# Row-max transposes moved two score tiles later in the three-bank PSUM ring, with position and wait counts renumbered

A Trainium2 kernel in raw Bass, reviewed for correctness before it was run.

## The reference

~~~python
import numpy as np
import jax
import jax.numpy as jnp
def _softmax(x, axis=-1):
    return jax.nn.softmax(x, axis=axis)
def _gelu(x):
    return jax.nn.gelu(x, approximate=True)
def _silu(x):
    return jax.nn.silu(x)
def _sigmoid(x):
    return jax.nn.sigmoid(x)
def _layernorm(x, axis=-1, eps=1e-05):
    m = jnp.mean(x, axis=axis, keepdims=True)
    v = jnp.var(x, axis=axis, keepdims=True)
    return (x - m) / jnp.sqrt(v + eps)
def _scatter_add(tgt, idx, src, axis=0):
    return tgt.at[idx].add(src)
def _segment_sum(src, seg, n):
    return jax.ops.segment_sum(src, seg, n)
kernel_name = 'mk_xattn_ffn_d1_seqx_r4_b64dce'
def setup_inputs(seed: int=0):
    np.random.seed(seed)
    _w = jnp.asarray
    def _rec_inputs():
        import jax
        import jax.numpy as jnp
        _rk = jax.random.key(seed)
        x = -0.0002928 + 1 * jax.random.normal(jax.random.fold_in(_rk, 1), (8, 512, 256), jnp.float32)
        _lenS = 512 - jax.random.randint(jax.random.fold_in(_rk, 7), (8,), 0, max(1, 512 // 4) + 1, jnp.int32)
        _lenS2 = 512 - jax.random.randint(jax.random.fold_in(_rk, 8), (8,), 0, max(1, 512 // 4) + 1, jnp.int32)
        _ctx_1024P = jax.random.normal(jax.random.fold_in(_rk, 11), (8, 16, 256), jnp.float32)
        _ctx_1024c = jax.random.dirichlet(jax.random.fold_in(_rk, 511), 0.3 * jnp.ones((16,), jnp.float32), (8, 512))
        _ctx_1024t = jnp.einsum('bsk,bkd->bsd', _ctx_1024c, _ctx_1024P)
        _ctx_1024t = _ctx_1024t * jax.lax.rsqrt(jnp.mean(jnp.square(_ctx_1024t)) + 1e-12) * 0.953939
        ctx_1024 = -1.39393e-06 + 0.999914 * (_ctx_1024t + 0.3 * jax.random.normal(jax.random.fold_in(_rk, 611), (8, 512, 256), jnp.float32))
        return (x, ctx_1024)
    x, ctx_1024 = _rec_inputs()
    def _L0_xattn_setup():
        import jax, jax.numpy as jnp
        import numpy as np
        import math
        NUM_HEADS = 16
        SIZE = 256
        HEAD_SIZE = SIZE // NUM_HEADS
        B, S = (2, 512)
        def _split_heads(x):
            b, s, _ = x.shape
            return x.reshape(b, s, NUM_HEADS, HEAD_SIZE).transpose(0, 2, 1, 3)
        key = jax.random.key(seed)
        ks = jax.random.split(key, 11)
        sc = 1.0 / math.sqrt(SIZE)
        inp = {'q': jax.random.normal(ks[0], (B, S, SIZE), dtype=jnp.float32), 'k': jax.random.normal(ks[1], (B, S, SIZE), dtype=jnp.float32), 'v': jax.random.normal(ks[2], (B, S, SIZE), dtype=jnp.float32), 'Wq': jax.random.normal(ks[3], (SIZE, SIZE), dtype=jnp.float32) * sc, 'bq': jax.random.normal(ks[4], (SIZE,), dtype=jnp.float32) * sc, 'Wk': jax.random.normal(ks[5], (SIZE, SIZE), dtype=jnp.float32) * sc, 'bk': jax.random.normal(ks[6], (SIZE,), dtype=jnp.float32) * sc, 'Wv': jax.random.normal(ks[7], (SIZE, SIZE), dtype=jnp.float32) * sc, 'bv': jax.random.normal(ks[8], (SIZE,), dtype=jnp.float32) * sc, 'Wo': jax.random.normal(ks[9], (SIZE, SIZE), dtype=jnp.float32) * sc, 'bo': jax.random.normal(ks[10], (SIZE,), dtype=jnp.float32) * sc}
        return inp
    _L0_xattn_all = _L0_xattn_setup()
    _L0_xattn_in = {k: v for k, v in _L0_xattn_all.items() if k in ('Wq', 'bq', 'Wk', 'bk', 'Wv', 'bv', 'Wo', 'bo')}
    del _L0_xattn_all
    def _L0_ffn_setup():
        import jax, jax.numpy as jnp
        import numpy as np
        NUM_GEMMS = 8
        HIDDEN = 256
        INTER = 1024
        key = jax.random.key(seed)
        k_x, k_w1, k_b1, k_w2, k_b2 = jax.random.split(key, 5)
        x = jax.random.normal(k_x, (8, 512, HIDDEN), dtype=jnp.float32)
        s1 = 1.0 / np.sqrt(HIDDEN)
        s2 = 1.0 / np.sqrt(INTER)
        W1 = jax.random.uniform(k_w1, (NUM_GEMMS, INTER, HIDDEN), jnp.float32, -s1, s1)
        b1 = jax.random.uniform(k_b1, (NUM_GEMMS, INTER), jnp.float32, -s1, s1)
        W2 = jax.random.uniform(k_w2, (NUM_GEMMS, HIDDEN, INTER), jnp.float32, -s2, s2)
        b2 = jax.random.uniform(k_b2, (NUM_GEMMS, HIDDEN), jnp.float32, -s2, s2)
        return {'x': x, 'W1': W1, 'b1': b1, 'W2': W2, 'b2': b2}
    _L0_ffn_all = _L0_ffn_setup()
    _L0_ffn_in = {k: v for k, v in _L0_ffn_all.items() if k in ('W1', 'b1', 'W2', 'b2')}
    del _L0_ffn_all
    return {'x': x, 'ctx_1024': ctx_1024, 'L0_xattn_Wq': _L0_xattn_in['Wq'], 'L0_xattn_bq': _L0_xattn_in['bq'], 'L0_xattn_Wk': _L0_xattn_in['Wk'], 'L0_xattn_bk': _L0_xattn_in['bk'], 'L0_xattn_Wv': _L0_xattn_in['Wv'], 'L0_xattn_bv': _L0_xattn_in['bv'], 'L0_xattn_Wo': _L0_xattn_in['Wo'], 'L0_xattn_bo': _L0_xattn_in['bo'], 'L0_ffn_W1': _L0_ffn_in['W1'], 'L0_ffn_b1': _L0_ffn_in['b1'], 'L0_ffn_W2': _L0_ffn_in['W2'], 'L0_ffn_b2': _L0_ffn_in['b2']}
def reference(x, ctx_1024, L0_xattn_Wq, L0_xattn_bq, L0_xattn_Wk, L0_xattn_bk, L0_xattn_Wv, L0_xattn_bv, L0_xattn_Wo, L0_xattn_bo, L0_ffn_W1, L0_ffn_b1, L0_ffn_W2, L0_ffn_b2):
    import jax
    import jax.numpy as jnp
    def _L0_xattn_ref(q, k, v, Wq, bq, Wk, bk, Wv, bv, Wo, bo):
        import jax, jax.numpy as jnp
        import numpy as np
        import math
        NUM_HEADS = 16
        SIZE = 256
        HEAD_SIZE = SIZE // NUM_HEADS
        B, S = (2, 512)
        def _split_heads(x):
            b, s, _ = x.shape
            return x.reshape(b, s, NUM_HEADS, HEAD_SIZE).transpose(0, 2, 1, 3)
        qh = _split_heads(q @ Wq.T + bq) / math.sqrt(HEAD_SIZE)
        kh = _split_heads(k @ Wk.T + bk)
        vh = _split_heads(v @ Wv.T + bv)
        scores = jnp.einsum('bhqd,bhkd->bhqk', qh, kh)
        attn = jax.nn.softmax(scores, axis=-1)
        ctx = jnp.einsum('bhqk,bhkd->bhqd', attn, vh)
        ctx = ctx.transpose(0, 2, 1, 3).reshape(q.shape[0], -1, SIZE)
        return ctx @ Wo.T + bo
    def _L0_ffn_ref(x, W1, b1, W2, b2):
        import jax, jax.numpy as jnp
        import numpy as np
        NUM_GEMMS = 8
        HIDDEN = 256
        INTER = 1024
        orig_shape = x.shape
        token_num = int(np.prod(orig_shape[:-1]))
        m = token_num // NUM_GEMMS
        xg = x.reshape(NUM_GEMMS, m, HIDDEN)
        h1 = jnp.einsum('gmh,goh->gmo', xg, W1) + b1[:, None, :]
        h2 = jnp.einsum('gmo,gho->gmh', h1, W2) + b2[:, None, :]
        return h2.reshape(orig_shape)
    x = x + _L0_xattn_ref(_layernorm(x, axis=-1), ctx_1024, ctx_1024, L0_xattn_Wq, L0_xattn_bq, L0_xattn_Wk, L0_xattn_bk, L0_xattn_Wv, L0_xattn_bv, L0_xattn_Wo, L0_xattn_bo)
    x = x + _L0_ffn_ref(_layernorm(x, axis=-1), L0_ffn_W1, L0_ffn_b1, L0_ffn_W2, L0_ffn_b2)
    return x
_drawn_inputs = setup_inputs
def setup_inputs(seed=0):
    import zlib
    import numpy as np
    out = dict(_drawn_inputs(seed))
    spreads = {}
    factors = {'L0_xattn_bq': 4.595, 'L0_xattn_bk': 8.0, 'L0_ffn_b1': 3.302, 'L0_ffn_b2': 3.791}
    for name, (base, spread) in spreads.items():
        noise = np.random.default_rng([zlib.crc32(name.encode()), seed]).standard_normal(out[name].shape)
        drawn = base * np.exp(spread * noise) if base else spread * noise
        out[name] = jnp.asarray(drawn.astype(out[name].dtype))
    for name, factor in factors.items():
        out[name] = (out[name] * factor).astype(out[name].dtype)
    return out
~~~

## The kernel before

This version passed the check below.

Parts that the change does not touch are left out, as marked.

~~~python
from contextlib import ExitStack
import concourse.bass as bass
from concourse import mybir
F32 = mybir.dt.float32
F32R = mybir.dt.float32r
ALU = mybir.AluOpType
ACT = mybir.ActivationFunctionType
AX = mybir.AxisListType
P = 128
B = 8
S = 512
D = 256
H = 16
HD = D // H
INTER = 1024
C = S // P
F = D // P
OC = INTER // P
QUADS = H // 4
UNITS = QUADS * 16
LEAD = 28
FIRST_LEAD = 26
EPS = 1e-5
SCALE = float(HD) ** -0.5
SLOTS = ((0, 0), (1, 0), (0, 1))
HALF = 64
KN, KS = HALF - 1, HALF
PAIRS = H // 2
NATS = 3
LAST = B - 1
B2_STEPS = 11
WQ, WK, WV, WO = range(4)
ST_HEADS = ((0, 0), (0, 1), (1, 0), (1, 1))
NAT_HEADS = ((0, 1), (0, 0), (1, 1), (1, 0))
STACKS = 2 * len(SLOTS) * 16
QK_ORDER = ((1, 0), (1, 1), (0, 0), (0, 1))
QK_BANKS = (0, 1, 0, 1)
FIRST_BANKS = (0, 1, 4, 5)
RING = UNITS + QUADS
STEPS = ((0, 0), (0, 1), (1, 0), (1, 1))
XT_UNITS = (1, 2)
K_UNITS = (5, 6, 8, 9)
Q_UNITS = (12, 13, 15, 16)
WO_UNITS = (20, 21, 23, 24)
V_UNITS = (28, 29, 31, 32)
YT_UNITS = (36, 37)
Z_UNITS = (40, 41, 43, 44)
B2_UNIT = 50
W21_UNITS = ({50: (0,), 51: (1,), 52: (2,), 53: (3, 4), 54: (5,), 55: (6,), 56: (7,)},
             {57: (0, 1), 58: (2,), 59: (3,), 60: (4,), 61: (5, 6), 62: (7,)})
LAST_ST = 42
LAST_WO_BANKS = (4, 5, 6, 1)
LAST_SUMS_BANK, LAST_INV_BANK = 2, 3
LAST_YT_BANKS = (4, 5)
LAST_Z_BANKS = (0, 3, 7, 2)
def xattn_ffn(nc, x, ctxT, wqT, bq, wkT, bk, wvT, bv, woT, bo, w1, b1, w2T, b2, out):
    with ExitStack() as stack:
        def sb(name, shape, dt=F32):
            return stack.enter_context(nc.sbuf_tensor(name, shape, dt))
        def pb(name):
            return stack.enter_context(nc.psum_tensor(name, [P, S], F32))
        def sem(name):
            return stack.enter_context(nc.semaphore(name))
# ... lines 64 to 94 left out
        vs = sb("vs", [P, C, H, 32])
        neg_max = sb("neg_max", [P, 2, P])
        max_hi = sb("max_hi", [16, P], F32R)
        probs = [sb(f"probs{i}", [P, 4, S]) for i in range(2)]
        even_ctx = sb("even_ctx", [P, S])
# ... lines 100 to 116 left out
        inv_dram = nc.dram_tensor("inv_dram", (4, 2, S), F32, kind="Internal").ap()
        w_in = probs[0][:, :, :].rearrange("p w (f d) -> p w f d", f=F)
        st_bank = [pb("st0"), pb("st1")]
        nat_bank = [pb(f"nat{i}") for i in range(NATS)]
        pv_bank = pb("pv")
        misc = [pb("misc0"), pb("misc1")]
        misc += st_bank + nat_bank + [pv_bank]
        const_qk = sem("const_qk")
        const_in = sem("const_in")
# ... lines 126 to 141 left out
        pv_done = sem("pv_done")
        maxT_done = sem("maxT_done")
        maxT_half = sem("maxT_half")
        xT_done = sem("xT_done")
        qk_done = sem("qk_done")
# ... lines 147 to 167 left out
        w21_ready = sem("w21_ready")
        max_done = sem("max_done")
        lo_ready = sem("lo_ready")
        v_ready = sem("v_ready")
# ... lines 172 to 181 left out
        attn_ready = sem("attn_ready")
        ctx_ready = sem("ctx_ready")
        y_loaded = sem("y_loaded")
        xbo_ready = sem("xbo_ready")
        yb_ready = sem("yb_ready")
        b2_step = sem("b2_step")
        b2_part_ready = sem("b2_part_ready")
        last_even = sem("last_even")
        last_comb = sem("last_comb")
        last_sums = sem("last_sums")
        last_recip = sem("last_recip")
        last_inv = sem("last_inv")
        last_attn = sem("last_attn")
        last_wo = sem("last_wo")
        last_y = sem("last_y")
        last_norm = sem("last_norm")
        last_z = sem("last_z")
        passed = {e.engine: sem(f"passed_{n}") for e, n in
                  ((nc.sync, "sp"), (nc.vector, "dve"), (nc.gpsimd, "pool"), (nc.tensor, "pe"))}
        def at_nat(n):
            return n + n // 16
        def at_maxT(g):
            return 17 * g + 16
        def ring(at):
            return nat_bank[at % NATS]
        def st_of(u, prep):
            return (st_bank + nat_bank)[u % 3] if not prep and u >= LAST_ST else st_bank[u % 2]
        def nats_of(b, u, post, prep):
            if not post and FIRST_LEAD + 2 * u < u + LEAD:
                return [(b, FIRST_LEAD + 2 * u + i) for i in range(2)]
            n = u + LEAD
            if n < UNITS:
                return [(b, n)]
            return [(b + 1, n - UNITS)] if prep else []
        def maxT_of(b, u, prep):
            n = u + LEAD
            if n % 16 or (n > UNITS and not prep):
                return None
            return (b, n // 16 - 1) if n <= UNITS else (b + 1, (n - UNITS) // 16 - 1)
        CONSTS_QK = 4 * 16
        CONSTS = 4 * 16
        def wait(eng, s, value):
            if not (isinstance(value, int) and value <= 0):
                eng.wait_ge(s, value)
        def wait_apart(eng, s, value):
            wait(eng, s, value)
            if not isinstance(value, int):
                eng.sem_inc(passed[eng.engine], 1)
        def turns(eng, turn):
            turn(0, False, True, True)
            turn(1, True, True, True)
            with eng.Fori(2, B - 2) as b:
                turn(b, True, True, True)
            turn(B - 2, True, True, False)
            turn(B - 1, True, False, False)
        block = stack.enter_context(nc.Block())
        @block.sync
        def _(sp):
            def load_x(b):
                sp.dma_start(x_in[:, :, :], x[b].rearrange("(p c) d -> p c d", c=C)).then_inc(x_loaded, 16)
            def load_ctx(b):
                sp.dma_start(ctx_in[:, :, :], ctxT[b].rearrange("f p s -> p f s")).then_inc(ctx_loaded, 16)
            def load_y(b):
                wait_apart(sp, stored, 32 * b)
                sp.dma_start(y[:, :, :], x[b].rearrange("(p c) d -> p c d", c=C)).then_inc(y_loaded, 16)
            def load_ffn(b):
                sp.dma_start(w1_in[:, :, :], w1[b].rearrange("(p o) d -> p o d", o=OC)).then_inc(ffn_loaded, 16)
                sp.dma_start(w2_in[:, :, :], w2T[b].rearrange("(p o) d -> p o d", o=OC)).then_inc(ffn_loaded, 16)
                sp.dma_start(b1_in[:, :], b1[b].rearrange("(p o) -> p o", o=OC)).then_inc(ffn_loaded, 16)
                sp.dma_start(b2_in[:, :], b2[b].rearrange("(a d) -> a d", a=1)).then_inc(ffn_loaded, 16)
            def stack_quad(b, g):
                wait_apart(sp, st_done, UNITS * (b - 1) + 16 * g + 16)
                rows = slice(64 * (g % 2), 64 * (g % 2) + 64)
                for which, dst in ((1, ks), (0, qs)):
                    wait_apart(sp, lo_ready, 4 * b + QK_ORDER.index((which, g // 2)) + 1)
                    for s, halves in enumerate(SLOTS):
                        src = (hi, lo)[halves[which]]
                        sp.dma_start(dst[s:P:4, 2 * g:2 * g + 2, :].bitcast(F32),
                                     src[rows, which, g // 2, :].bitcast(F32)).then_inc(stacked[g], 16)
            def store_max(b, g):
                wait_apart(sp, max_done, RING * b + at_maxT(g) + 1)
                wait_apart(sp, st_done, UNITS * (b - 1) + 16 * g + 16)
                dst = qs[KN:P:HALF, 2 * g:2 * g + 2, :].bitcast(F32)
                sp.dma_start(dst.rearrange("a h (c t) -> a (h c) t", c=C),
                             max_hi[:, :].bitcast(F32)).then_inc(max_rows, 16)
            def store_out(b, half):
                wait_apart(sp, out_ready, 2 * b + half + 1)
                sp.dma_start(out[b].rearrange("(p c) d -> p c d", c=C)[:, 2 * half:2 * half + 2, :],
                             y[:, 2 * half:2 * half + 2, :]).then_inc(stored, 16)
            def gather_sums(b, pair):
                n = 2 * b + pair
                wait_apart(sp, even_out, n + 1)
                wait_apart(sp, odd_copied, n + 1)
                wait_apart(sp, recip_ready, n)
                sp.dma_start(sums[0:64, :], even_sum[16:P:32, :]).then_inc(sums_in, 16)
                sp.dma_start(sums[64:P, :], odd_sum[0:P:32, :]).then_inc(sums_in, 16)
            def save_inverse(b, pair):
                n = 2 * b + pair
                wait_apart(sp, recip_ready, n + 1)
                wait_apart(sp, inv_ready, 16 * n)
                for t in range(2):
# ... lines 283 to 291 left out
            def turn(b, post, prep, load):
                if post:
                    gather_sums(b - 1, 1)
                store_max(b, 1)
                if post:
                    stack_quad(b, 3)
                if load:
                    wait_apart(sp, norm_ready[0], 4 * (b + 2))
                    load_x(b + 2)
                if post:
                    save_inverse(b - 1, 1)
                    spread_inverse(b - 1, 1)
                    wait_apart(sp, w21_done, 2 * b)
                    wait_apart(sp, b2_part_ready, b)
                    load_ffn(b)
                store_max(b, 2)
                if prep:
                    stack_quad(b + 1, 0)
                if load:
                    wait_apart(sp, ctx_ready, b + 2)
                    load_ctx(b + 2)
                if prep:
                    stack_quad(b + 1, 1)
                gather_sums(b, 0)
                store_max(b, 3)
                save_inverse(b, 0)
                spread_inverse(b, 0)
                if post:
                    store_out(b - 1, 0)
                    store_out(b - 1, 1)
                if prep:
                    stack_quad(b + 1, 2)
                load_y(b)
                if prep:
                    store_max(b + 1, 0)
            def load_w(which, src, done):
                sp.dma_start(w_in[:, which], src.rearrange("(f p) d -> p f d", p=P)).then_inc(done, 16)
            load_x(0)
            load_ctx(0)
            load_w(WK, wkT, const_qk)
            sp.dma_start(bqk[:, 1, :], bk).then_inc(const_qk, 16)
            load_w(WQ, wqT, const_qk)
            sp.dma_start(bq_in[:, :], bq).then_inc(const_qk, 16)
            load_w(WV, wvT, const_in)
            sp.dma_start(bv_all[:, 0, :], bv.partition_broadcast(P)).then_inc(const_in, 16)
# ... lines 337 to 342 left out
            for g in range(QUADS):
# ... lines 344 to 348 left out
                if g == 3:
                    store_max(0, 0)
                stack_quad(0, g)
            turns(sp, turn)
            store_out(LAST, 0)
            store_out(LAST, 1)
            sp.wait_ge(stored, 32 * B)
        @block.tensor
        def _(pe):
            mm = nc.tensor.matmul
            def stay_warm(n, bank):
                for _ in range(n):
                    mm(misc[bank][:, 0:P], ones[:, :], ident[:, :], start=True, stop=True)
            def nat(b, n):
                g, c, (jj, jp) = n // 16, n % 16 // 4, NAT_HEADS[n % 4]
                rows = slice(HALF * jp, HALF * jp + KN)
                if n % 16 == 0:
                    wait(pe, stacked[g], STACKS * (b + 1))
                at = at_nat(n)
                wait(pe, max_done, RING * b + {0: -1, 1: 0, 2: -2}.get(at, at - 2))
                mm(ring(at)[:, :], qs[rows, 2 * g + jj, c * P:(c + 1) * P], ks[rows, 2 * g + jj, :],
                   start=True, stop=True).then_inc(nat_done, 1)
            def maxT(b, g, rows):
                at = at_maxT(g)
                wait_apart(pe, max_done, RING * b + at)
                cols = slice(rows.start, rows.stop)
                return nc.tensor.transpose(ring(at)[:, cols],
                                           neg_max[rows, g % 2, :], ident[rows, cols])
            def st(b, u, prep):
                g, kc, (jj, jp) = u // 16, u % 16 // 4, ST_HEADS[u % 4]
                rows = slice(HALF * jp, HALF * jp + KS)
                if u % 16 == 0:
                    wait(pe, max_rows, 16 * (4 * b + g + 1))
                wait(pe, exp_done, UNITS * b + u - (2 if not prep and u >= LAST_ST + 2 else 1))
                mm(st_of(u, prep)[:, :], ks[rows, 2 * g + jj, kc * P:(kc + 1) * P], qs[rows, 2 * g + jj, :],
                   start=True, stop=True).then_inc(st_done, 1)
            def pv(b, n):
                g, kc = n // 4, n % 4
                if kc == 0:
                    wait(pe, v_stacked, 4 * b + g + 1)
                    pair = 2 * b + g // 2
                    if g % 2:
                        wait(pe, even_out, pair + 1)
                    else:
                        wait(pe, odd_out, pair)
                wait(pe, exp_done, UNITS * b + 4 * n + 4)
                for j in range(4):
                    last = mm(pv_bank[32 * j:32 * j + 32, :], vs[:, kc, 4 * g + j, :],
                              probs[n % 2][:, j, :], start=(kc == 0), stop=(kc == 3),
                              tile_position=(0, 32 * j), skip_group_check=True)
                last.then_inc(pv_done, 1)
            def product(dst, left, right, start=True, stop=True):
                for n, (i, j) in enumerate(((0, 0), (1, 0), (0, 1))):
                    last = mm(dst, left[i], right[j], start=start and n == 0, stop=stop and n == 2)
                return last
            def halves(pair, *index):
                return [t[index] for t in pair]
            ALL = slice(None)
            TILES = (slice(0, HALF), slice(HALF, P))
            TERMS = ((0, 0), (1, 0), (0, 1))
            def order(phase):
                return (0, 1) if phase == 0 else (1, 0)
            def crossed(job, count, phase):
                if phase == 1:
                    wait_apart(pe, half_done[job], count)
            def transposeT(bank, f, done):
                for c in range(C):
                    last = nc.tensor.transpose(misc[bank][:, c * P:(c + 1) * P],
                                               normed[:, c, f * P:(f + 1) * P], ident[:, :])
                last.then_inc(done, 1)
            def transposed(phase, job, done):
                for c in range(C):
                    for t in order(phase):
                        f, rows = t ^ phase, TILES[t]
                        last = nc.tensor.transpose(misc[f][:, c * P + HALF * t:c * P + HALF * t + HALF],
                                                   normed[rows, c, f * P:(f + 1) * P], ident[rows, rows])
                        if c == C - 1:
                            last.then_inc(done if phase else half_done[job], 1)
            def xT(b, f, bank):
                wait(pe, norm_ready[0], 4 * b + 4)
                transposeT(bank, f, xT_done)
            def qk(b, i, bank, f):
                which, m = QK_ORDER[i]
                src, w = ((normedT_hi, normedT_lo), WQ) if which == 0 else ((ctx_hi, ctx_lo), WK)
                last = product(misc[bank][:, :], halves((w_hi, w_lo), ALL, w, f, slice(m * P, (m + 1) * P)),
                               halves(src, ALL, f, ALL), start=(f == 0), stop=(f == F - 1))
                if f == F - 1:
                    last.then_inc(qk_done, 1)
            def qk_step(which, phase, f):
                src, w = ((normedT_hi, normedT_lo), WQ) if which == 0 else ((ctx_hi, ctx_lo), WK)
                for n, (i, j) in enumerate(TERMS):
                    for t in order(phase):
                        m, rows = t ^ phase, TILES[t]
                        last = mm(misc[m][:, :], (w_hi, w_lo)[i][rows, w, f, m * P:(m + 1) * P], src[j][rows, f, :],
                                  start=(phase == 0 and f == 0 and n == 0), stop=(phase == 1 and f == F - 1 and n == 2))
                        if f == F - 1 and n == 2:
                            last.then_inc(qk_done if phase else half_done["qk"[which]], 1)
            def rows_step(job, lefts, rights, phase, s, done):
                top = 2 * len(lefts) - 2
                for f in range(F):
                    for n, (i, j) in enumerate(TERMS[:top + 1]):
                        for t in order(phase):
                            half, rows = t ^ phase, TILES[t]
                            c = 2 * half + s
                            last = mm(misc[half][:, s * D:(s + 1) * D], lefts[i][rows, f, c * P:(c + 1) * P],
                                      rights[j](rows, f), start=(phase == 0 and s == 0 and f == 0 and n == 0),
                                      stop=(phase == 1 and s == 1 and f == F - 1 and n == top), skip_group_check=True)
                            if s == 1 and f == F - 1 and n == top:
                                last.then_inc(done if phase else half_done[job], 1)
            def weight(w):
                return [lambda rows, f, part=part: part[rows, w, f, :] for part in (w_hi, w_lo)]
            def merged():
                return [lambda rows, f: w21[rows, f, :]]
            def v(b, c, bank):
                for f in range(F):
# ... lines 464 to 468 left out
            def wo_part(dst, c, f):
                return mm(dst, attnT[:, f, c * P:(c + 1) * P], wo_in[:, f, :], start=(f == 0), stop=(f == F - 1))
            def b2sum(b):
                wait(pe, b2_part_ready, b + 1)
                mm(misc[0][:, D:2 * D], ones[:, :], b2_part[:, 0, :], start=True, stop=False,
                   skip_group_check=True).then_inc(b2_done, 1)
            def z_part(dst, c, f, start):
                return mm(dst, yT_in[:, f, c * P:(c + 1) * P], w21[:, f, :], start=start, stop=(f == F - 1))
            def w21_part(n, bank):
                f, o = n // OC, n % OC
# ... lines 479 to 482 left out
            def w21_step(phase, o, b2):
                for t in order(phase):
                    f, rows = t ^ phase, TILES[t]
                    last = mm(misc[f][:, 0:D], w1_in[rows, o, f * P:(f + 1) * P], w2_in[rows, o, :],
                              start=(phase == 0 and o == 0 and not (b2 and f == 0)),
                              stop=(phase == 1 and o == OC - 1), skip_group_check=True)
                    if o == OC - 1:
                        last.then_inc(w21_done if phase else half_done["w21"], 1)
            def jobs(b, u, post, prep):
                if prep and u in XT_UNITS:
                    phase = XT_UNITS.index(u)
                    if phase == 0:
                        wait(pe, w21_ready, b if post else 1)
                        wait(pe, b2_ready, b if post else 0)
                        wait_apart(pe, norm_ready[0], 4 * b + 8)
                    crossed("xT", 2 * b + 2, phase)
# ... lines 499 to 515 left out
                if post and u in WO_UNITS:
                    phase, half = STEPS[WO_UNITS.index(u)]
                    if u == WO_UNITS[0]:
                        wait(pe, w21_ready, b)
                        wait(pe, b2_ready, b)
                        wait(pe, raw_ready[0], 2 * b + 2 if prep else 0)
                        wait(pe, attn_ready, 2 * b)
                    if half == 0:
                        crossed("wo", 2 * b, phase)
                    rows_step("wo", (attnT,), [lambda rows, f: wo_in[rows, f, :]], phase, half, wo_done)
                if prep and u in V_UNITS:
                    phase, half = STEPS[V_UNITS.index(u)]
                    if u == V_UNITS[0]:
                        wait(pe, y_ready, 2 * b if post else 0)
                        wait(pe, raw_ready[0], 2 * b + 2)
                    if half == 0:
                        crossed("v", 2 * b + 2, phase)
                    rows_step("v", (ctx_hi, ctx_lo), weight(WV), phase, half, v_done)
                if post and u in YT_UNITS:
                    phase = YT_UNITS.index(u)
                    if phase == 0:
                        wait(pe, v_ready, 2 * b + 4 if prep else 0)
                        wait(pe, y_ready, 2 * b)
                        wait_apart(pe, norm_ready[1], 4 * b)
                    crossed("yT", 2 * b, phase)
                    transposed(phase, "yT", yT_done)
                if post and u in Z_UNITS:
                    phase, half = STEPS[Z_UNITS.index(u)]
                    if u == Z_UNITS[0]:
                        wait(pe, yT_ready, 2 * b)
                        wait(pe, w21_ready, b)
                    if half == 0:
                        crossed("z", 2 * b, phase)
                    rows_step("z", (yT_in,), merged(), phase, half, z_done)
                for phase in range(2):
                    for o in W21_UNITS[phase].get(u, ()) if post else ():
                        if phase == 0 and o == 0:
                            wait(pe, out_ready, 2 * b)
                            wait(pe, ffn_loaded, 64 * (b + 1))
                        if o == 0:
                            crossed("w21", 2 * b, phase)
                        w21_step(phase, o, prep)
            def turn(b, post, prep, load):
                for u in range(UNITS):
                    turned = maxT_of(b, u, prep)
                    if turned:
                        maxT(*turned, TILES[1]).then_inc(maxT_half, 1)
                    st(b, u, prep)
                    for row, n in nats_of(b, u, post, prep):
                        nat(row, n)
                    if turned:
                        wait_apart(pe, maxT_half, 4 * turned[0] + turned[1])
                        maxT(*turned, TILES[0]).then_inc(maxT_done, 1)
                    if u % 4 == 2:
                        if prep and u == B2_UNIT:
                            wait(pe, out_ready, 2 * b if post else 0)
                            wait(pe, v_ready, 2 * b + 4)
                            b2sum(b)
                        if u > 4:
                            pv(b, u // 4 - 1)
                        elif post:
                            pv(b - 1, 15)
                    jobs(b, u, post, prep)
            pe.wait_ge(pool_set, 3)
            pe.wait_ge(dve_set, 1)
            stay_warm(24, 7)
            pe.wait_ge(ctx_ready, 1)
            pe.wait_ge(w_ready, 1)
            for f in range(F):
                qk(0, 0, FIRST_BANKS[0], f)
            xT(0, 0, 2)
            xT(0, 1, 3)
            for f in range(F):
                qk(0, 1, FIRST_BANKS[1], f)
            pe.wait_ge(xT_ready, 2)
            pe.wait_ge(w_ready, 2)
            for i in (2, 3):
                for f in range(F):
                    qk(0, i, FIRST_BANKS[i], f)
            pe.wait_ge(w_ready, 3)
            for c in range(C):
                v(0, c, 6 + c // 2)
            pe.wait_ge(lo_ready, 4)
            pe.wait_ge(dve_set, 5)
            pe.wait_ge(v_ready, 2)
            for n in range(FIRST_LEAD):
                if n == 16:
                    maxT(0, 0, slice(0, P)).then_inc(maxT_done, 1)
                nat(0, n)
                if n == 0:
                    pe.wait_ge(ffn_loaded, 64)
                if n < F * OC:
                    w21_part(n, n // OC)
            pe.wait_ge(rows_set, 2)
            pe.wait_ge(ones_in, 16)
            turns(pe, turn)
            pv(LAST, 15)
            pe.wait_ge(last_comb, 1)
            pe.wait_ge(exp_done, UNITS * B)
            for c in range(C):
                last = mm(misc[LAST_SUMS_BANK][:, 8 * c:8 * c + 8], odd_sum[:, c * P:(c + 1) * P],
                          pick[:, :, :].rearrange("p j t -> p (j t)"), start=True, stop=True)
            last.then_inc(last_sums, 1)
            pe.wait_ge(attn_ready, 2 * LAST + 1)
            pe.wait_ge(max_done, RING * B)
            pe.wait_ge(out_ready, 2 * LAST)
            pe.wait_ge(w21_ready, B)
            for c in range(C):
                wo_part(misc[LAST_WO_BANKS[c]][:, 0:D], c, 0)
            pe.wait_ge(last_recip, 1)
            for c in range(C):
                last = mm(misc[LAST_INV_BANK][:, c * P:(c + 1) * P],
                          even_sum[:, c * P:(c + 1) * P], ident[:, :], start=True, stop=True)
            last.then_inc(last_inv, 1)
            pe.wait_ge(odd_out, 2 * B)
            stay_warm(10, 7)
            pe.wait_ge(last_attn, 1)
            for c in range(C):
                wo_part(misc[LAST_WO_BANKS[c]][:, 0:D], c, 1).then_inc(last_wo, 1)
            pe.wait_ge(b2_part_ready, B)
            for c in range(C):
                mm(misc[LAST_Z_BANKS[c]][:, 0:D], ones[:, :], b2_part[:, 0, :], start=True, stop=False)
            pe.wait_ge(last_y, C)
            stay_warm(15, LAST_YT_BANKS[0])
            pe.wait_ge(norm_ready[1], 4 * LAST + 1)
# ... lines 641 to 651 left out
        def _(act):
# ... lines 653 to 718 left out
            def turn(b, post, prep, load):
                for u in range(UNITS):
# ... lines 721 to 733 left out
                    if post:
                        if u == 31:
                            wait(act, xT_done, 2 * (b + 2) if prep else 0)
                            wait(act, yT_done, 2 * (b - 1))
                        if u in (31, 32):
# ... lines 739 to 745 left out
                    if load:
                        if u == 56:
                            wait(act, yT_done, 2 * b if post else 0)
                            wait(act, xT_done, 2 * (b + 2))
                        if u in (56, 57):
# ... lines 751 to 777 left out
            act.wait_ge(w_ready, 3)
            act.wait_ge(ctx_loaded, 32)
            ctx_split(1)
            act.wait_ge(xT_done, 2)
            normalise(0, 1, x_in, 0, C)
            turns(act, turn)
            act.wait_ge(yT_done, 2 * LAST)
            normalise(1, LAST, y, 3, C)
            yT_copy(LAST, 0, LAST_YT_BANKS[0])
        @block.vector
        def _(dve):
            def row_max(b, n):
                g = n // 16
                wait(dve, nat_done, UNITS * b + n + 1)
                if n % 16 == 0:
                    wait(dve, maxT_done, 4 * b + g - 1)
                jj, jp = NAT_HEADS[n % 4]
                col = 8 * jp + 4 * jj + n % 16 // 4
                dve.tensor_reduce(neg_max[:, g % 2, col:col + 1], ring(at_nat(n))[:, :], AX.X, ALU.max,
                                  negate=True).then_inc(max_done, 1)
            def max_row(b, g):
                wait(dve, maxT_done, 4 * b + g + 1)
                wait(dve, max_rows, 16 * (4 * b + g))
                dve.tensor_copy(max_hi[:, :], ring(at_maxT(g))[0:16, 0:P]).then_inc(max_done, 1)
            def statistics(which, b, src, c0, c1):
                wait(dve, aggr_done[which], 4 * b)
                for c in range(c0, c1):
                    dve.bn_stats(stats[which][:, c, :], src[:, c, :]).then_inc(stat_done[which], 1)
            def aggregate(which, b):
                wait(dve, stat_done[which], 4 * b + 4)
                wait_apart(dve, norm_ready[which], 4 * b)
                for c in range(C):
                    dve.bn_aggr(mean_var[which][:, c, :], stats[which][:, c, :]).then_inc(aggr_done[which], 1)
            def lo_half(b, i, bank):
                which, m = QK_ORDER[i]
                wait(dve, hi_ready, 4 * b + i + 1)
                dve.scalar_tensor_tensor(lo[:, which, m, :], misc[bank][:, :], bqk[:, which, m:m + 1],
                                         hi[:, which, m, :].bitcast(F32), ALU.add,
                                         ALU.subtract).then_inc(lo_ready, 1)
            def rest(dst, src, hi_part, done):
                dve.tensor_tensor(dst, src, hi_part.bitcast(F32), ALU.subtract).then_inc(done, 1)
            def xT_rest(b, f, bank):
                wait(dve, xT_hi, 2 * b + f + 1)
                wait(dve, qk_done, 4 * b)
# ... lines 822 to 835 left out
            def w_rest(w):
                wait(dve, w_hi_ready, (WK, WQ, WV).index(w) + 1)
                dve.scalar_tensor_tensor(w_lo[:, w], w_in[:, w], SCALE if w == WQ else 1.0,
                                         w_hi[:, w].bitcast(F32), ALU.mult, ALU.subtract).then_inc(w_ready, 1)
            def v_copy(b, half, bank):
# ... lines 841 to 855 left out
                wait_apart(dve, inv_saved, 32 * n)
                dve.reciprocal(inv_small[:, :], sums[:, :]).then_inc(recip_ready, 1)
            def y_half(b, half, bank):
                wait(dve, wo_done, 2 * b + 2)
                wait(dve, xbo_ready, b + 1)
                dve.tensor_tensor(y[:, 2 * half:2 * half + 2, :],
                                  misc[bank][:, :].rearrange("p (c d) -> p c d", c=2),
                                  y[:, 2 * half:2 * half + 2, :], ALU.add).then_inc(y_ready, 1)
                wait(dve, y_ready, 2 * b + half + 1)
                statistics(1, b, y, 2 * half, 2 * half + 2)
            def out_half(b, half, bank):
                wait(dve, z_done, 2 * b + 2)
                wait(dve, yb_ready, b + 1)
                dve.tensor_tensor(y[:, 2 * half:2 * half + 2, :],
                                  misc[bank][:, :].rearrange("p (c d) -> p c d", c=2),
                                  y[:, 2 * half:2 * half + 2, :], ALU.add).then_inc(out_ready, 1)
            def turn(b, post, prep, load):
                for u in range(UNITS):
                    turned = maxT_of(b, u, prep)
                    if turned:
                        max_row(*turned)
                    for row, n in nats_of(b, u, post, prep):
                        row_max(row, n)
                    if prep and u == XT_UNITS[-1]:
                        xT_move(b + 1, 1)
                    if post and u == 3:
                        odd_quad(b - 1, 1)
                    if prep and u == K_UNITS[-1]:
                        qk_move(b + 1, 1, 0)
                    if post and u == 10:
                        invert(b - 1, 1)
                    if prep and u == Q_UNITS[-1]:
                        qk_move(b + 1, 0, 0)
                    if post:
                        if u in (24, 25):
                            y_half(b - 1, u - 24, u - 24)
                        if u == 26:
                            aggregate(1, b - 1)
                    if prep and u in (32, 33):
                        v_copy(b + 1, u - 32, u - 32)
                    if u == 35:
# ... lines 897 to 910 left out
            dve.memset(ones[:, :], 1.0).then_inc(dve_set, 1)
            dve.memset(neg_max[:, :, :], 0.0)
            dve.memset(ks[:, :, :].bitcast(F32), 0.0).then_inc(dve_set, 1)
            dve.wait_ge(pool_set, 3)
# ... lines 915 to 920 left out
            dve.tensor_copy(pick[:, :, 0], halves[:, 1, :, 0])
            dve.tensor_copy(pick[:, :, 1], halves[:, 0, :, 0]).then_inc(dve_set, 1)
            w_rest(WK)
            dve.wait_ge(ctx_hi_ready, 1)
            rest(ctx_lo[:, :, :], ctx_in[:, :, :], ctx_hi[:, :, :], ctx_ready)
            w_rest(WQ)
            dve.wait_ge(act_set, 1)
            lo_half(0, 0, FIRST_BANKS[0])
            for f in range(F):
                xT_rest(0, f, 2 + f)
            lo_half(0, 1, FIRST_BANKS[1])
            w_rest(WV)
            lo_half(0, 2, FIRST_BANKS[2])
            lo_half(0, 3, FIRST_BANKS[3])
            v_copy(0, 0, 6)
            v_copy(0, 1, 7)
            dve.wait_ge(x_loaded, 32)
            statistics(0, 1, x_in, 0, 4)
            aggregate(0, 1)
            for n in range(FIRST_LEAD):
                if n == 16:
                    max_row(0, 0)
                row_max(0, n)
            turns(dve, turn)
            dve.wait_ge(pv_done, 16 * B)
            dve.wait_ge(last_even, 1)
            dve.scalar_tensor_tensor(odd_sum[:, :], pv_bank[:, :], half_lo[:, 0:1], odd_sum[:, :],
                                     ALU.mult, ALU.add).then_inc(last_comb, 1)
            dve.wait_ge(even_masked, 2 * B)
            dve.wait_ge(attn_ready, 2 * LAST + 1)
            dve.scalar_tensor_tensor(pair_ctx[:, :], pv_bank[:, :], half_hi[:, 0:1], even_ctx[:, :],
                                     ALU.mult, ALU.add).then_inc(odd_out, 1)
            dve.wait_ge(last_sums, 1)
            dve.wait_ge(inv_saved, 32 * (2 * LAST + 1))
            dve.reciprocal(inv_small[:, :], misc[LAST_SUMS_BANK][:, 0:32]).then_inc(recip_ready, 1)
            dve.wait_ge(recip_ready, 2 * B)
            dve.tensor_copy(even_sum[:, :].rearrange("p (k i) -> p k i", i=HD),
                            inv_small[:, :].unsqueeze(2).to_broadcast([P, 32, HD])).then_inc(last_recip, 1)
            dve.wait_ge(last_inv, 1)
            dve.wait_ge(odd_out, 2 * B)
            dve.wait_ge(wo_done, 2 * LAST)
            dve.tensor_tensor(attnT[:, 1, :], pair_ctx[:, :], misc[LAST_INV_BANK][:, :],
                              ALU.mult).then_inc(last_attn, 1)
# ... lines 964 to 985 left out
        def _(pool):
# ... lines 987 to 1017 left out
            def v_stack(b, g):
                wait(pool, v_ready, 2 * b + 2)
                wait_apart(pool, pv_done, 16 * (b - 1) + 4 * g + 4)
                at = 16 * (g % 2)
                pool.tensor_copy(vs[:, :, 4 * g:4 * g + 4, at:at + 16],
                                 v_nat[:, :, 64 * g:64 * g + 64].rearrange("p c (h d) -> p c h d", h=4))\
                    .then_inc(v_stacked, 1)
# ... lines 1025 to 1108 left out
def kernel(**inputs):
# ... lines 1110 to 1113 left out
    def by_quad(w):
        heads = w.reshape((2, 2, 2, 2, HD) + w.shape[1:])
        return np.moveaxis(heads, 2, 4).reshape(w.shape)
    wo_rows = a["L0_xattn_Wo"].T.reshape(2, 2, 4, HD, D).transpose(0, 2, 1, 3, 4).reshape(D, D)
    arrays = {
# ... lines 1119 to 1135 left out
    args = [nc.dram_tensor(k, v.shape, mybir.dt.from_np(v.dtype), kind="ExternalInput").ap()
            for k, v in arrays.items()]
    args.append(nc.dram_tensor("out", (B, S, D), F32, kind="ExternalOutput").ap())
    xattn_ffn(nc, *args)
    r = run_bass_kernel_spmd(nc, [arrays], core_ids=[0])
    return r.results[0]["out"]
~~~

## The change

The transpose of each quad's row maxima used to sit directly behind the quad's sixteenth score tile, so the tensor engine stalled until the vector engine had reduced that last tile. The change lets two tiles of the next quad go first (`TURN_AFTER = 2`), so the reductions are done by the time the transpose needs them. The ring positions become 2, 19, 36 and 53. Quad 3's transpose takes position 2 of the next batch, batch 0 fills that position with a harmless one-column memset, and the last batch places its final transpose in `nat_bank[1]`.

~~~diff
--- before.py
+++ after.py
@@ -36,8 +36,9 @@
 QK_ORDER = ((1, 0), (1, 1), (0, 0), (0, 1))
 QK_BANKS = (0, 1, 0, 1)
 FIRST_BANKS = (0, 1, 4, 5)
 RING = UNITS + QUADS
+TURN_AFTER = 2
 STEPS = ((0, 0), (0, 1), (1, 0), (1, 1))
 XT_UNITS = (1, 2)
 K_UNITS = (5, 6, 8, 9)
 Q_UNITS = (12, 13, 15, 16)
@@ -198,11 +199,13 @@
         last_z = sem("last_z")
         passed = {e.engine: sem(f"passed_{n}") for e, n in
                   ((nc.sync, "sp"), (nc.vector, "dve"), (nc.gpsimd, "pool"), (nc.tensor, "pe"))}
         def at_nat(n):
-            return n + n // 16
-        def at_maxT(g):
-            return 17 * g + 16
+            return n + (n + 16 - TURN_AFTER) // 16
+        def at_maxT(g, prep):
+            return 17 * ((g + 1) % 4) + (TURN_AFTER if prep or g < 3 else 0)
+        def bank_of_maxT(g, prep):
+            return nat_bank[at_maxT(g, prep) % NATS if prep or g < 3 else 1]
         def ring(at):
             return nat_bank[at % NATS]
         def st_of(u, prep):
             return (st_bank + nat_bank)[u % 3] if not prep and u >= LAST_ST else st_bank[u % 2]
@@ -213,9 +216,9 @@
             if n < UNITS:
                 return [(b, n)]
             return [(b + 1, n - UNITS)] if prep else []
         def maxT_of(b, u, prep):
-            n = u + LEAD
+            n = u + LEAD - TURN_AFTER
             if n % 16 or (n > UNITS and not prep):
                 return None
             return (b, n // 16 - 1) if n <= UNITS else (b + 1, (n - UNITS) // 16 - 1)
         CONSTS_QK = 4 * 16
@@ -257,10 +260,10 @@
                     for s, halves in enumerate(SLOTS):
                         src = (hi, lo)[halves[which]]
                         sp.dma_start(dst[s:P:4, 2 * g:2 * g + 2, :].bitcast(F32),
                                      src[rows, which, g // 2, :].bitcast(F32)).then_inc(stacked[g], 16)
-            def store_max(b, g):
-                wait_apart(sp, max_done, RING * b + at_maxT(g) + 1)
+            def store_max(b, g, prep=True):
+                wait_apart(sp, max_done, RING * (b + g // 3) + at_maxT(g, prep) + 1)
                 wait_apart(sp, st_done, UNITS * (b - 1) + 16 * g + 16)
                 dst = qs[KN:P:HALF, 2 * g:2 * g + 2, :].bitcast(F32)
                 sp.dma_start(dst.rearrange("a h (c t) -> a (h c) t", c=C),
                              max_hi[:, :].bitcast(F32)).then_inc(max_rows, 16)
@@ -312,9 +315,9 @@
                     load_ctx(b + 2)
                 if prep:
                     stack_quad(b + 1, 1)
                 gather_sums(b, 0)
-                store_max(b, 3)
+                store_max(b, 3, prep)
                 save_inverse(b, 0)
                 spread_inverse(b, 0)
                 if post:
                     store_out(b - 1, 0)
@@ -367,13 +370,13 @@
                 at = at_nat(n)
                 wait(pe, max_done, RING * b + {0: -1, 1: 0, 2: -2}.get(at, at - 2))
                 mm(ring(at)[:, :], qs[rows, 2 * g + jj, c * P:(c + 1) * P], ks[rows, 2 * g + jj, :],
                    start=True, stop=True).then_inc(nat_done, 1)
-            def maxT(b, g, rows):
-                at = at_maxT(g)
-                wait_apart(pe, max_done, RING * b + at)
+            def maxT(b, g, rows, prep=True):
+                at = at_maxT(g, prep)
+                wait_apart(pe, max_done, RING * (b + g // 3) + (at - TURN_AFTER if prep or g < 3 else 0))
                 cols = slice(rows.start, rows.stop)
-                return nc.tensor.transpose(ring(at)[:, cols],
+                return nc.tensor.transpose(bank_of_maxT(g, prep)[:, cols],
                                            neg_max[rows, g % 2, :], ident[rows, cols])
             def st(b, u, prep):
                 g, kc, (jj, jp) = u // 16, u % 16 // 4, ST_HEADS[u % 4]
                 rows = slice(HALF * jp, HALF * jp + KS)
@@ -558,15 +561,15 @@
             def turn(b, post, prep, load):
                 for u in range(UNITS):
                     turned = maxT_of(b, u, prep)
                     if turned:
-                        maxT(*turned, TILES[1]).then_inc(maxT_half, 1)
+                        maxT(*turned, TILES[1], prep).then_inc(maxT_half, 1)
                     st(b, u, prep)
                     for row, n in nats_of(b, u, post, prep):
                         nat(row, n)
                     if turned:
                         wait_apart(pe, maxT_half, 4 * turned[0] + turned[1])
-                        maxT(*turned, TILES[0]).then_inc(maxT_done, 1)
+                        maxT(*turned, TILES[0], prep).then_inc(maxT_done, 1)
                     if u % 4 == 2:
                         if prep and u == B2_UNIT:
                             wait(pe, out_ready, 2 * b if post else 0)
                             wait(pe, v_ready, 2 * b + 4)
@@ -598,9 +601,9 @@
             pe.wait_ge(lo_ready, 4)
             pe.wait_ge(dve_set, 5)
             pe.wait_ge(v_ready, 2)
             for n in range(FIRST_LEAD):
-                if n == 16:
+                if n == 16 + TURN_AFTER:
                     maxT(0, 0, slice(0, P)).then_inc(maxT_done, 1)
                 nat(0, n)
                 if n == 0:
                     pe.wait_ge(ffn_loaded, 64)
@@ -616,9 +619,9 @@
                 last = mm(misc[LAST_SUMS_BANK][:, 8 * c:8 * c + 8], odd_sum[:, c * P:(c + 1) * P],
                           pick[:, :, :].rearrange("p j t -> p (j t)"), start=True, stop=True)
             last.then_inc(last_sums, 1)
             pe.wait_ge(attn_ready, 2 * LAST + 1)
-            pe.wait_ge(max_done, RING * B)
+            pe.wait_ge(max_done, RING * B + 1)
             pe.wait_ge(out_ready, 2 * LAST)
             pe.wait_ge(w21_ready, B)
             for c in range(C):
                 wo_part(misc[LAST_WO_BANKS[c]][:, 0:D], c, 0)
@@ -794,12 +797,12 @@
                 jj, jp = NAT_HEADS[n % 4]
                 col = 8 * jp + 4 * jj + n % 16 // 4
                 dve.tensor_reduce(neg_max[:, g % 2, col:col + 1], ring(at_nat(n))[:, :], AX.X, ALU.max,
                                   negate=True).then_inc(max_done, 1)
-            def max_row(b, g):
+            def max_row(b, g, prep=True):
                 wait(dve, maxT_done, 4 * b + g + 1)
                 wait(dve, max_rows, 16 * (4 * b + g))
-                dve.tensor_copy(max_hi[:, :], ring(at_maxT(g))[0:16, 0:P]).then_inc(max_done, 1)
+                dve.tensor_copy(max_hi[:, :], bank_of_maxT(g, prep)[0:16, 0:P]).then_inc(max_done, 1)
             def statistics(which, b, src, c0, c1):
                 wait(dve, aggr_done[which], 4 * b)
                 for c in range(c0, c1):
                     dve.bn_stats(stats[which][:, c, :], src[:, c, :]).then_inc(stat_done[which], 1)
@@ -872,9 +875,9 @@
             def turn(b, post, prep, load):
                 for u in range(UNITS):
                     turned = maxT_of(b, u, prep)
                     if turned:
-                        max_row(*turned)
+                        max_row(*turned, prep)
                     for row, n in nats_of(b, u, post, prep):
                         row_max(row, n)
                     if prep and u == XT_UNITS[-1]:
                         xT_move(b + 1, 1)
@@ -937,10 +940,12 @@
             dve.wait_ge(x_loaded, 32)
             statistics(0, 1, x_in, 0, 4)
             aggregate(0, 1)
             for n in range(FIRST_LEAD):
-                if n == 16:
+                if n == 16 + TURN_AFTER:
                     max_row(0, 0)
+                if n == TURN_AFTER:
+                    dve.memset(neg_max[:, 1, P - 1:P], 0.0).then_inc(max_done, 1)
                 row_max(0, n)
             turns(dve, turn)
             dve.wait_ge(pv_done, 16 * B)
             dve.wait_ge(last_even, 1)
~~~

## The check

The check is the build for the chip, then a run in the instruction-level simulator with its race detector on. The run must end, and the outputs must be finite and agree with the reference within bounds. The ways it can end:

A. it passes
B. a data race: two accesses to the same memory (SBUF, PSUM or DRAM) that nothing orders, a PSUM bank conflict among them
C. a semaphore race: a wait that different increments can meet, or an increment or clear that is not ordered with a wait and can change what the wait sees
D. deadlock or hang: instructions wait on each other for ever, whether the build finds the cycle, the simulator stops, or the run times out
E. NaN or inf turns up in an output or on the way
F. wrong values: finite, but they differ from the reference by more than the check allows
G. a read of memory that was never written or still holds another tile's data, or an access out of bounds
H. the build refuses the kernel: no space, an operand or instruction that the hardware rules do not allow, or a check of the builder such as low-precision accumulation
I. the chip stops the program with an error

## The review, before the run

**Ring numbering.** `n + (n + 14) // 16` sends n=0,1 to 0,1; 2..17 to 3..18; 18..33 to 20..35; 34..49 to 37..52; 50..63 to 54..67. The holes 2, 19, 36, 53 are exactly `at_maxT` for g=3 (previous batch), 0, 1, 2.

The vector engine emits in that order. At u=6, 22, 38, 54 `max_row` precedes `row_max` of n=34, 50, 2', 18' (a prime marks the next batch). The prologue does the same at n=18.

**Count of `max_done`.** Batch 0 has 64 reductions, three `max_row` and the memset, so 68. Batches 1..7 have 64 + 1 + 3 = 68. The last `max_row(7,3)` makes 545, matching `RING * B + 1` and `store_max(7,3,False)`, which waits for 68·8+0+1. All increments come from one in-order engine.

**Bank reuse in PSUM.** A transpose at position `at` waits for `at - 2`, so positions through at-3 are done.
- g=0: wait 17 covers n=15 at 16, the previous user of bank 1.
- g=1: wait 34 covers n=31 at 33, bank 0.
- g=2: wait 51 covers n=47 at 50, bank 2.
- g=3: wait 68(b+1) covers n=63 at 67; the previous user of bank 2 is 65.

Score tiles at positions 3 and above wait `at - 2`, which covers at-3. Positions 0' and 1' reuse the banks of 66 and 67 and wait -1 and 0. Position 5' reuses the bank of the transpose at 2' and waits 3. The Trainium skill's PSUM page says sharing a bank and quadrant between engines is an error rather than a stall; these waits exclude it.

**Row tiles.** The two transpose halves write one bank from different row tiles. `wait_apart(pe, maxT_half, ...)` still separates them, with (0,1) as count 1 and (7,3) as 31. The shift is even, so the 1,0,1,0 tile alternation with `st` and `nat` is kept. `pv`, which now falls in the same units, uses another bank.

**`neg_max` halves.** The two early reductions write half (g+1)%2 while the transpose reads half g%2. `wait(dve, maxT_done, 4 * b + g - 1)` guards reuse: n=32 needs `maxT(b,0)`, n=0' needs `maxT(b,2)`, n=16' needs `maxT(b,3)`. All of these are issued earlier.

**Memset.** It writes column 127 of half 1. Reductions use columns 0..15, and `max_row` reads transposed rows 0..15. The initial clear is ordered before it through `dve_set`, PE and `nat_done`. PE's first read of half 1 waits for 34.

**`max_hi`.** Each `max_row` still waits `max_rows` for the preceding store, and each store waits for the new position plus one.

**Deadlock.** Stores now depend on two tiles of the next quad.
- `store_max(b,1)` needs `stack_quad(b,2)`, from the previous turn.
- `store_max(b,2)` needs `stack_quad(b,3)`, earlier in SP's turn.
- `store_max(b,3)` needs `stack_quad(b+1,0)`, also earlier.
- `store_max(b+1,0)` needs `stack_quad(b+1,1)`, also earlier.
- In the prologue `store_max(0,0)` follows stacks 0..2.

Consumers `st` at u=16, 32, 48, 64 come ten units after the transposes at 6, 22, 38, 54. The visible vector work in the two-unit delays is only reductions. The omitted lines after `if u == 35:` cannot be read in full.

**Last batch.** This deserves the least trust. `maxT(7,3)` waits 544 and uses `nat_bank[1]`, last used at position 67. From u=42 `st_of` borrows only `nat_bank[0]`, and the transpose's wait at u=38 orders its last reduction. `LAST_WO_BANKS` reuses nat1 only after 545. At u=54 `maxT_of` returns None without `prep`.

**Build and numerics.** Call signatures match, `prep` reaches PE, DVE and SP alike, and the values moved are unchanged. No new shape or dtype appears except a [128,1] fp32 SBUF memset.

Chances: A 90%, B 3%, C 1%, D 3%, E 0.5%, F 1%, G 0.5%, H 0.5%, I 0.5%.

Forecast: A.

## The result

The version passed the check. It also gave the right result on a Trainium2 chip.

## An earlier try

An earlier version of this change failed with a data race:

~~~text
PsumBankConflict: PSUM bank conflict (core 0): PE WRITE(nat0) and the earlier DVE READ(nat0) both use PSUM bank 2, partitions 0-31, and nothing orders them: the earlier instruction is DVE instruction #781 and engine PE is only synchronized with DVE instructions through #780. Two engines may not access one 2048-byte PSUM bank within the same 32-partition quadrant at the same time, reads included and whether or not their bytes overlap (here partitions 0-15 on DVE and 0-127 on PE): the bank is one single-ported RAM per partition and the hardware does not arbitrate. On trn2 the NEFF runs to completion and NRT reports TRAINIUM_NC_ERROR_TYPE_PSUM_COLLISION (NRT_EXEC_COMPLETED_WITH_ERR, code 1004), a colliding read can return corrupted data and a colliding Activation or DVE write is mostly dropped; measured for every pairing of a PE write, an Activation read or write and a DVE read or write in one block, clean across quadrants and across banks. Order the two with a semaphore wait, or put them on different banks. (neuron-cc's scheduler fences such pairs, in a pass concourse does not run; Tile serializes the accesses to each PSUM bank.)
[cut]
~~~

From that version to this one:

~~~diff
--- before.py
+++ after.py
@@ -197,18 +197,20 @@
         last_y = sem("last_y")
         last_norm = sem("last_norm")
         last_z = sem("last_z")
         passed = {e.engine: sem(f"passed_{n}") for e, n in
                   ((nc.sync, "sp"), (nc.vector, "dve"), (nc.gpsimd, "pool"), (nc.tensor, "pe"))}
         def at_nat(n):
             return n + (n + 16 - TURN_AFTER) // 16
         def at_maxT(g, prep):
             return 17 * ((g + 1) % 4) + (TURN_AFTER if prep or g < 3 else 0)
+        def bank_of_maxT(g, prep):
+            return nat_bank[at_maxT(g, prep) % NATS if prep or g < 3 else 1]
         def ring(at):
             return nat_bank[at % NATS]
         def st_of(u, prep):
             return (st_bank + nat_bank)[u % 3] if not prep and u >= LAST_ST else st_bank[u % 2]
         def nats_of(b, u, post, prep):
             if not post and FIRST_LEAD + 2 * u < u + LEAD:
                 return [(b, FIRST_LEAD + 2 * u + i) for i in range(2)]
             n = u + LEAD
             if n < UNITS:
@@ -367,19 +369,19 @@
                     wait(pe, stacked[g], STACKS * (b + 1))
                 at = at_nat(n)
                 wait(pe, max_done, RING * b + {0: -1, 1: 0, 2: -2}.get(at, at - 2))
                 mm(ring(at)[:, :], qs[rows, 2 * g + jj, c * P:(c + 1) * P], ks[rows, 2 * g + jj, :],
                    start=True, stop=True).then_inc(nat_done, 1)
             def maxT(b, g, rows, prep=True):
                 at = at_maxT(g, prep)
                 wait_apart(pe, max_done, RING * (b + g // 3) + (at - TURN_AFTER if prep or g < 3 else 0))
                 cols = slice(rows.start, rows.stop)
-                return nc.tensor.transpose(ring(at)[:, cols],
+                return nc.tensor.transpose(bank_of_maxT(g, prep)[:, cols],
                                            neg_max[rows, g % 2, :], ident[rows, cols])
             def st(b, u, prep):
                 g, kc, (jj, jp) = u // 16, u % 16 // 4, ST_HEADS[u % 4]
                 rows = slice(HALF * jp, HALF * jp + KS)
                 if u % 16 == 0:
                     wait(pe, max_rows, 16 * (4 * b + g + 1))
                 wait(pe, exp_done, UNITS * b + u - (2 if not prep and u >= LAST_ST + 2 else 1))
                 mm(st_of(u, prep)[:, :], ks[rows, 2 * g + jj, kc * P:(kc + 1) * P], qs[rows, 2 * g + jj, :],
                    start=True, stop=True).then_inc(st_done, 1)
@@ -793,19 +795,19 @@
                 if n % 16 == 0:
                     wait(dve, maxT_done, 4 * b + g - 1)
                 jj, jp = NAT_HEADS[n % 4]
                 col = 8 * jp + 4 * jj + n % 16 // 4
                 dve.tensor_reduce(neg_max[:, g % 2, col:col + 1], ring(at_nat(n))[:, :], AX.X, ALU.max,
                                   negate=True).then_inc(max_done, 1)
             def max_row(b, g, prep=True):
                 wait(dve, maxT_done, 4 * b + g + 1)
                 wait(dve, max_rows, 16 * (4 * b + g))
-                dve.tensor_copy(max_hi[:, :], ring(at_maxT(g, prep))[0:16, 0:P]).then_inc(max_done, 1)
+                dve.tensor_copy(max_hi[:, :], bank_of_maxT(g, prep)[0:16, 0:P]).then_inc(max_done, 1)
             def statistics(which, b, src, c0, c1):
                 wait(dve, aggr_done[which], 4 * b)
                 for c in range(c0, c1):
                     dve.bn_stats(stats[which][:, c, :], src[:, c, :]).then_inc(stat_done[which], 1)
             def aggregate(which, b):
                 wait(dve, stat_done[which], 4 * b + 4)
                 wait_apart(dve, norm_ready[which], 4 * b)
                 for c in range(C):
                     dve.bn_aggr(mean_var[which][:, c, :], stats[which][:, c, :]).then_inc(aggr_done[which], 1)
~~~

## Which parts matter

Each of these was run through the same check:

- the change without its part at lines 562 to 568 (from `maxT(*turned, TILES[1]).then_inc(maxT_half, 1)`) of the kernel before: passed the check

## Why

**Last transpose, last batch.** This is the one place an earlier try got wrong. With `prep` false and g = 3, `at_maxT` returns 0, and that try used `ring(0)`, which is `nat_bank[0]`. The transpose sits at u=38 of the last turn, since 38 + 28 - 2 = 64.

From u=42, `st_of` indexes `(st_bank + nat_bank)[u % 3]`. That list starts st0, st1, nat0, so `st` first writes nat0 at u=44. There `st` waits only on `exp_done`, and no shown PE wait from the transpose to that write covers `max_row(7, 3)`. The first later PE wait shown that depends on `max_row(7, 3)` is `max_rows` at u=48.

The race report fits: a DVE read of nat0 on partitions 0-15, the shape of `[0:16, 0:P]`, against a later PE write on 0-127. The fix changes only the bank for g = 3 without `prep`, and the race is gone, which pins the read to `max_row(7, 3)`.

nat1 avoids that clash because `st` never borrows it, and the tail's `wo_part` writes it only after `max_done` reaches 545. Its previous user is n=63 at position 67 (63 + 77 // 16), and the transpose waits `RING * 8 + 0` = 544. The version before had its last transpose at 67, also nat1, so the clash arose from the renumbering.

**The count 544.** Before that wait, DVE has issued 512 reductions and 31 `max_row` (24 for g = 0 to 2, seven for g = 3). That is 543, and `dve.memset(neg_max[:, 1, P - 1:P], 0.0).then_inc(max_done, 1)` makes 544. Without the memset, PE would wait at u=38 for an increment that only `max_row(7, 3)` could supply, and that instruction stands behind `maxT_done` from the same transpose: a hang (not run).

**Other transposes.** A transpose at position p waits for p - 2 increments, so positions through p - 3 are done. For g = 0, 1, 2 these are 16, 33 and 50, which hold n = 15, 31 and 47: both the last tile of the quad and the previous user of the bank. For g = 3 the wait `RING * (b + 1)` covers n=63 at 67, and the previous user of nat2 at 65.

**neg_max.** The two tiles that now go first write half `(g + 1) % 2`, while the transpose reads half `g % 2`. `wait(dve, maxT_done, 4 * b + g - 1)` guards the reuse.

**SP order.** Each `store_max` but the last, `store_max(7, 3)`, now needs two tiles of the next quad. The matching `stack_quad` is issued earlier in SP's program in every case, and `store_max(0, 0)` follows stacks 0 to 2.

**What the left-out part shows.** With lines 562 to 568 as before, PE calls `maxT` with `prep=True`. For (7, 3) the wait is still 544, but PE writes nat2 while DVE reads nat1, which still holds the score tile of n=63. That version passed too. The likely reason is that softmax is unchanged by any shift that is constant over the keys of one query, and `store_max` supplies one value per query. Raw scores in place of negated maxima would then cancel, as long as exp stays in range.

The line that fills the matching row of `ks` is not printed, so this is a reading. The consequence is plain all the same: a pass does not show that the last quad's maxima are the true ones. In the final version the code does: PE and DVE both use `bank_of_maxT(g, prep)`. No run left out the memset or the changed waits one at a time.

## On a chip

The version also gave the right result on a Trainium2 chip, so nothing about its output values on that run is left open; nothing shown gives its speed. The Trainium skill's PSUM page says the hardware does not arbitrate bank conflicts, so freedom from them at other timings rests on the semaphore waits in the code, which the race detector checked.

## The review in hindsight

The forecast was right, and the review put its least trust in the right place. The deciding step was "From u=42 `st_of` borrows only `nat_bank[0]`", together with "uses `nat_bank[1]`, last used at position 67". Those two facts separate this version from the earlier try, which put the same transpose in nat0 and raced with a borrowed score tile. The total of 545 was also counted out from reductions, `max_row` and the memset.

There is one real gap. The review noted "`prep` reaches PE, DVE and SP alike" and "the values moved are unchanged", but did not ask what the output would show if PE and DVE disagreed on the bank. The run without the PE part has that disagreement and still passes. The reference's `jax.nn.softmax` and the one-value-per-query destination in `store_max` would have suggested beforehand that errors in these maxima can cancel. The agreement of writer and reader had to be established from the code, which the review did.

## What to carry to other kernels

When a ring of PSUM banks is renumbered, recheck the tail where another user borrows one of its banks: the earlier try lost its order there although the main ring waits were sound. Count a cumulative semaphore through the first and last batch, with any filler increments. A row maximum that softmax cancels can be taken from the wrong bank and still pass, so compare the writer's and the reader's bank expressions directly.
